# A change to a kernel

A Trainium2 kernel in raw Bass for eight cores. Each change is traced through the code before it is run; then its result is given, and at the end why.

## The inputs

From the reference program:

~~~python
kernel_name = 'mk_recurrent_d1_jaxref_2048_9d3a5e'
def setup_inputs(seed: int = 0):
    np.random.seed(seed)
    _w = jnp.asarray
    def _L0_attn_setup():
        import jax, jax.numpy as jnp
        import numpy as np
        D_HEAD = 64
        WINDOW = 64
        ROPE_BASE = 10000.0
        def _rope(x):
            L, d = (x.shape[-2], x.shape[-1])
            half = d // 2
            inv_freq = 1.0 / ROPE_BASE ** (jnp.arange(half, dtype=jnp.float32) / half)
            ang = jnp.arange(L, dtype=jnp.float32)[:, None] * inv_freq
            cos, sin = (jnp.cos(ang), jnp.sin(ang))
            x1, x2 = (x[..., :half], x[..., half:])
            return jnp.concatenate([x1 * cos - x2 * sin, x1 * sin + x2 * cos], axis=-1)
        key = jax.random.key(seed)
        ks = jax.random.split(key, 4)
        B, L, D, H = (4, 2048, 2048, 2048)
        nh = H // D_HEAD
        S = 16
        u = jax.random.normal(ks[0], (B, L, D), jnp.float32)
        Wqkv = jax.random.normal(ks[1], (3 * H, D), jnp.float32) / np.sqrt(D)
        bqkv = jnp.zeros((3 * H,), jnp.float32)
        Wo = jax.random.normal(ks[2], (D, H), jnp.float32) / np.sqrt(H)
        bo = jnp.zeros((D,), jnp.float32)
        sinks = jax.random.normal(ks[3], (nh, S, D_HEAD), jnp.float32) / np.sqrt(D_HEAD)
        return {'u': u, 'Wqkv': Wqkv, 'bqkv': bqkv, 'Wo': Wo, 'bo': bo, 'sinks': sinks}
    _L0_attn_in = _L0_attn_setup()
    def _L0_ffn_setup():
        import jax, jax.numpy as jnp
        import numpy as np
        HIDDEN = 2048
        INTER = 8192
        BATCH, LOCAL_SEQ = (2, 4096)
        key = jax.random.key(seed)
        k1, k2, k3 = jax.random.split(key, 3)
        h_shard = jax.random.normal(k1, (BATCH, LOCAL_SEQ, HIDDEN), dtype=jnp.float32)
        w_gate_up = jax.random.normal(k2, (2 * INTER, HIDDEN), dtype=jnp.float32) * 0.02
        w_down = jax.random.normal(k3, (HIDDEN, INTER), dtype=jnp.float32) * 0.02
        return {'h_shard': h_shard, 'w_gate_up': w_gate_up, 'w_down': w_down}
    _L0_ffn_in = _L0_ffn_setup()
    _d = {
        "L0_attn_u": _L0_attn_in["u"],
        "L0_attn_Wqkv": _L0_attn_in["Wqkv"],
        "L0_attn_bqkv": _L0_attn_in["bqkv"],
        "L0_attn_Wo": _L0_attn_in["Wo"],
        "L0_attn_bo": _L0_attn_in["bo"],
        "L0_attn_sinks": _L0_attn_in["sinks"],
        "L0_ffn_w_gate_up": _L0_ffn_in["w_gate_up"],
        "L0_ffn_w_down": _L0_ffn_in["w_down"],
    }
    _x0 = _d["L0_attn_u"]
    _d["L0_attn_u"] = jax.random.normal(jax.random.fold_in(jax.random.key(seed), 1), (2, 4096, 2048), dtype=_x0.dtype)
    del _x0
    return _d
~~~

## The kernel

This version passes the check below. Parts that the changes do not touch are left out, as marked.

~~~python
import numpy as np
from contextlib import ExitStack
import concourse.bass as bass
import concourse.mybir as mybir
from concourse.bass_utils import run_bass_kernel_spmd
F32 = mybir.dt.float32
BF16 = mybir.dt.bfloat16
AF = mybir.ActivationFunctionType
OP = mybir.AluOpType
B, L, D = 2, 4096, 2048
NCORE = 8
TOK = 1024
HALO = 64
EXT = TOK + 2 * HALO
NT = EXT // 128
DH = 64
NH = 32
NS = 16
NEG = 1.0e30
NQUAD = 8
WIN = 208
LAG = 6
NU = 128
NRING = 6
NGRP = 64
NBLK = 8
LAST_TICK = NU + LAG
M1, M3, M4, M7, M5, M2, M6 = range(7)
W_FFN = NQUAD * 6
W_OUT = W_FFN + NBLK * 24
W_ALL = W_OUT + 16
def w_group(i):
    return W_FFN + 24 * (i // 8) + 2 * (i % 8)
def w_down(b, op):
    return W_FFN + 24 * b + 16 + op
def build_program2():
    nc = bass.Bass("TRN2", target_bir_lowering=False)
    d_u = nc.dram_tensor("u_ext", [EXT, D], F32, kind="ExternalInput").ap()
    d_xt = nc.dram_tensor("x_feat", [D, TOK], F32, kind="ExternalInput").ap()
    d_wqkv = nc.dram_tensor("wqkv_pack", [48, 128, 2048], F32, kind="ExternalInput").ap()
    d_wo = nc.dram_tensor("wo_pack", [16, 128, 2048], F32, kind="ExternalInput").ap()
    d_wgu = nc.dram_tensor("wgu_pack", [128, 128, 2048], F32, kind="ExternalInput").ap()
    d_wd = nc.dram_tensor("wd_pack", [64, 128, 2048], F32, kind="ExternalInput").ap()
    d_bias = nc.dram_tensor("bias_pc", [128, 64], F32, kind="ExternalInput").ap()
    d_sinkt = nc.dram_tensor("sinks_t", [128, 16 * NS], F32, kind="ExternalInput").ap()
    d_sinkn = nc.dram_tensor("sinks_n", [NS, 2048], F32, kind="ExternalInput").ap()
    d_ck = nc.dram_tensor("ck", [128, EXT], F32, kind="ExternalInput").ap()
    d_sk = nc.dram_tensor("sk", [128, EXT], F32, kind="ExternalInput").ap()
    d_masks = nc.dram_tensor("masks", [128, 4 * 128], F32, kind="ExternalInput").ap()
    d_ident = nc.dram_tensor("ident", [128, 128], F32, kind="ExternalInput").ap()
    d_consts = nc.dram_tensor("consts", [128, 4], F32, kind="ExternalInput").ap()
    d_out = nc.dram_tensor("out", [D, TOK], F32, kind="ExternalOutput").ap()
    d_oscr = nc.dram_tensor("o_scr", [16, 128, TOK], BF16, kind="Internal").ap()
    with ExitStack() as glob:
        eg = glob.enter_context
        def sem(name):
            return eg(nc.semaphore(name))
        base = 16512
        def at(name, off, shape, dt):
            return nc.alloc_sbuf_tensor_at(name, shape, dt, offset=base + off)
        O_XN, O_RING, O_CONST, O_S, O_T = 0, 36864, 61440, 69632, 94208
        O_SNAP, O_G, O_H, O_GSB, O_X = 104448, 110592, 118784, 135168, 200704
        xn = at("xn", O_XN, [128, 16, EXT], BF16)
        ring = [at(f"ring{i}", O_RING + 4096 * i, [128, 2048], BF16) for i in range(NRING)]
        c0 = O_CONST
        bias = at("bias", c0, [128, 64], F32)
        ident = at("id_bf", c0 + 256, [128, 128], BF16)
        masks = at("masks_bf", c0 + 512, [128, 4, 2, 64], BF16)
# ... lines 69 to 88 left out
        st_k = [at("st_k0", O_G + 4096, [128, EXT], BF16), at("st_k1", O_X + 9088, [128, EXT], BF16)]
        ck_t = at("ck_t", O_H, [128, EXT], F32)
        sk_t = at("sk_t", O_H + 4608, [128, EXT], F32)
        st_v = [at(f"st_v{i}", O_H + 9216 + 2304 * i, [128, EXT], BF16) for i in range(2)]
        cq_t = at("cq_t", O_S + 16384, [128, TOK], F32)
        sq_t = at("sq_t", O_S + 20480, [128, TOK], F32)
        o_att = O_GSB
        q_bd = [at(f"q_bd{i}", o_att + 26176 * i, [128, 2, 16, 128], BF16) for i in range(2)]
        k_f = [at(f"k_f{i}", o_att + 8192 + 26176 * i, [128, 2, NT, 144], BF16) for i in range(2)]
        v_t = [at(f"v_t{i}", o_att + 13376 + 26176 * i, [128, NT, 256], BF16) for i in range(2)]
# ... lines 99 to 109 left out
        bank = [eg(nc.psum_tensor(f"bank{i}", [128, 512], F32)) for i in range(6)]
        sT = ExitStack()
        tbank = [sT.enter_context(nc.psum_tensor(f"tbank{i}", [128, 8, 128], BF16)) for i in range(2)]
        sT.close()
        bank += [eg(nc.psum_tensor(f"bank{i + 6}", [128, 512], F32)) for i in range(2)]
# ... lines 115 to 124 left out
        s_xt = sem("xn_turned")
# ... lines 126 to 128 left out
        s_w = [sem(f"w_loaded{i}") for i in range(NRING)]
        s_mm = sem("proj_done")
        s_rope = sem("rotated")
        s_comb = sem("rope_summed")
        s_vev = sem("v_evicted")
        s_ks = sem("sinks_copied")
        s_qst = [sem(f"q_staged{i}") for i in range(2)]
        s_kst = [sem(f"k_staged{i}") for i in range(2)]
        s_vt = [sem(f"v_turned{i}") for i in range(2)]
        s_e = [sem(f"e_copied{i}") for i in range(2)]
        s_sc = sem("scores_done")
        s_mk = sem("scores_masked")
# ... lines 141 to 145 left out
        s_pv = sem("pv_done")
# ... lines 147 to 164 left out
        s_add = sem("residual_added")
        s_out = [sem(f"out_stored{i}") for i in range(3)]
        QA, QB, KA, KB, V0, V1 = range(6)
        order0 = [(KA, 0), (KB, 0), (QA, 0), (QB, 0), (KA, 1), (KB, 1), (V0, 0), (V0, 1), (V1, 0),
                  (V1, 1), (QA, 1), (QB, 1), (KA, 2), (KB, 2), (V0, 2), (V1, 2)]
        order1 = [(QA, 0), (QB, 0), (QA, 1), (QB, 1), (KA, 0), (KB, 0), (KA, 1), (KB, 1), (KA, 2),
                  (KB, 2), (V0, 0), (V0, 1), (V0, 2), (V1, 0), (V1, 1), (V1, 2)]
        unit = [(g,) + x for g in range(NQUAD) for x in (order1 if g else order0)]
        is_v = [1 if x[1] >= V0 else 0 for x in unit]
        v_upto = [sum(is_v[:n + 1]) for n in range(len(unit))]
        qk_upto = [n + 1 - v_upto[n] for n in range(len(unit))]
        end_of = {}
        for n, (g, w, part) in enumerate(unit):
            end_of[g, w] = n
        NV = 6
        def span(w, part):
            return (HALO + 512 * part, 512) if w in (QA, QB) else (384 * part, 384)
        beside = [[] for _ in range(16 * NQUAD)]
        step = 0
        for n in range(16, 16 * NQUAD):
            if n < 20:
                continue
            g, k = n // 16, n % 16
            beside[n].append(step)
            step += 1
            if 2 <= g <= 5 and k == 8:
                beside[n].append(step)
                step += 1
        assert step == NU - 16
        def ticks_at(q):
            k = NU - 16 + q // 2
            return [k] if q % 2 == 0 and k < LAST_TICK else []
        def early(i):
            return i < 6
# ... lines 199 to 206 left out
        def act_n(j, x):
            return 4 * j + {"12": 1, "11": 2, "21": 3, "22": 4}[x]
        def pool_h(j):
            return 2 * (j + 1) + 2 * min(j + 1, 3)
        def pool_g(j, x):
            return pool_h(j - 1) + (1 if x == "11" else 2)
        def load_u(s, i):
            if i >= 4:
                s.wait_ge(s_xn, i - 3)
            s.dma_start(out=u_buf[i % 4][:], in_=d_u[i * 128:(i + 1) * 128, :]).then_inc(s_u[i % 4], 16)
        def stage_q(s, g, j):
            if j == 0:
                s.wait_ge(s_comb, 5 * g + (4 if g == 0 else 2))
                if g >= 2:
                    s.wait_ge(s_sc, 16 * (g - 1))
                if g <= 1:
                    s.wait_ge(s_zst, 3)
            for half in range(2):
                h, lo = j // 2, (j // 2) * 64 + half * 32
                s.dma_start(out=q_bd[g % 2][lo:lo + 32, j % 2, :, 64 * h:64 * h + 64],
                            in_=st_q[half][32 * j:32 * j + 32, :].rearrange("p (n q) -> p n q", n=16)
                            ).then_inc(s_qst[g % 2], 16)
        def stage_k(s, g, j):
            if j == 0:
                s.wait_ge(s_comb, 5 * g + 5)
                if g >= 2:
                    s.wait_ge(s_sc, 16 * (g - 1))
            for half in range(2):
                lo = (j // 2) * 64 + half * 32
                s.dma_start(out=k_f[g % 2][lo:lo + 32, j % 2, :, 0:128],
                            in_=st_k[half][32 * j:32 * j + 32, :].rearrange("p (t c) -> p t c", t=NT)
                            ).then_inc(s_kst[g % 2], 16)
        def turn_v(s, g, pp):
            s.wait_ge(s_vev, NV * g + ((5 + pp) if g == 0 else 3 * (pp + 1)))
            if g >= 2:
                s.wait_ge(s_pv, 16 * (g - 1))
            s.dma_start_transpose(out=v_t[g % 2][:, :, pp * 128:(pp + 1) * 128],
                                  in_=st_v[pp][:]).then_inc(s_vt[pp], 16)
        def copy_sinks(s, g):
            if g >= 2:
                s.wait_ge(s_pv, 16 * (g - 1))
            if g <= 1:
                s.wait_ge(s_zero, 1)
                s.wait_ge(s_msk, 48)
            s.dma_start(out=e_lo[g % 2][0:NS, :, :],
                        in_=sinkn[:, g * 256:(g + 1) * 256].unsqueeze(1).to_broadcast([NS, 8, 256])
                        ).then_inc(s_e[g % 2], 16)
            s.dma_start(out=e_hi[g % 2][112:128, :, :],
                        in_=sinkn[:, g * 256:(g + 1) * 256].unsqueeze(1).to_broadcast([NS, 8, 256])
                        ).then_inc(s_e[g % 2], 16)
        def copy_e(s, g):
            s.wait_ge(s_vt[0], 16 * (g + 1))
            s.wait_ge(s_vt[1], 16 * (g + 1))
            s.dma_start(out=e_lo[g % 2][16:80, :, :], in_=v_t[g % 2][0:64, 1:9, :]).then_inc(s_e[g % 2], 16)
            s.dma_start(out=e_hi[g % 2][48:112, :, :], in_=v_t[g % 2][64:128, 0:8, :]).then_inc(s_e[g % 2], 16)
        def turn_p(s, u):
            s.wait_ge(s_nm, u + 1)
            if u >= 6:
                s.wait_ge(s_pv, u - 5)
            s.dma_start_transpose(out=p_t[u % 6][:], in_=p_bf[u % 6][:]).then_inc(s_pt[u % 6], 16)
        def store_o(s, c):
            s.wait_ge(s_oev, 8 * (c + 1))
            s.dma_start(out=d_oscr[c], in_=o_buf[c % 2][:]).then_inc(s_ost[c % 2], 16)
        def tick_sync(s, k):
            if 0 <= k - 1 < NU:
                turn_p(s, k - 1)
            if k >= LAG + 9 and (k - LAG - 9) % 8 == 0:
                store_o(s, (k - LAG - 9) // 8)
        def run_sync(s):
            s.dma_start(out=consts[:], in_=d_consts).then_inc(s_cst, 16)
            load_u(s, 0)
            load_u(s, 1)
            s.dma_start(out=bias[:], in_=d_bias).then_inc(s_cst, 16)
            load_u(s, 2)
            s.wait_ge(s_u[2], 16)
            load_u(s, 3)
            s.dma_start(out=ck_t[:], in_=d_ck).then_inc(s_tab, 16)
            s.dma_start(out=sk_t[:], in_=d_sk).then_inc(s_tab, 16)
            for i in range(4, NT):
                load_u(s, i)
            for j in range(4):
                stage_q(s, 0, j)
            for j in range(4):
                stage_k(s, 0, j)
            copy_sinks(s, 0)
            turn_v(s, 0, 0)
            turn_v(s, 0, 1)
            copy_e(s, 0)
            for n in range(16, 16 * NQUAD):
                g, k = n // 16, n % 16
                for x in beside[n]:
                    tick_sync(s, x)
                if k in (5, 6, 7, 8):
                    stage_q(s, g, k - 5)
                if k in (11, 12, 13, 14):
                    stage_k(s, g, k - 11)
                if k == 9:
                    copy_sinks(s, g)
                if k == 15:
                    turn_v(s, g, 0)
                if k == 1 and g >= 2:
                    turn_v(s, g - 1, 1)
                if k == 3 and g >= 2:
                    copy_e(s, g - 1)
            for q in range(7 * NBLK):
                for k in ticks_at(q):
                    tick_sync(s, k)
                    if k == NU - 16:
                        turn_v(s, NQUAD - 1, 1)
                    if k == NU - 14:
                        copy_e(s, NQUAD - 1)
            store_o(s, 15)
            s.wait_ge(s_p, 7 * NGRP)
# ... lines 320 to 336 left out
        def load_w(p, w):
            o = w - NRING
            if o >= W_OUT:
                p.wait_ge(s_op, 2 * (o - W_OUT + 1))
            elif o >= W_FFN and (o - W_FFN) % 24 >= 16:
                b, op = (o - W_FFN) // 24, (o - W_FFN) % 24 - 16
                p.wait_ge(s_dn, 32 * b + 4 * (op + 1))
            elif o >= W_FFN:
                i = 8 * ((o - W_FFN) // 24) + ((o - W_FFN) % 24) // 2
                p.wait_ge(s_p, 7 * i + M2 + 1)
                p.wait_ge(s_ws, 5 * (i + 1))
            elif o >= 0:
                p.wait_ge(s_mm, end_of[o // 6, o % 6] + 1)
            if w >= W_OUT:
                src = d_wo[w - W_OUT]
            elif w >= W_FFN and (w - W_FFN) % 24 >= 16:
                src = d_wd[8 * ((w - W_FFN) // 24) + (w - W_FFN) % 24 - 16]
            elif w >= W_FFN:
                src = d_wgu[16 * ((w - W_FFN) // 24) + (w - W_FFN) % 24]
            else:
                src = d_wqkv[w]
            p.dma_start(out=ring[w % NRING][:], in_=src).then_inc(s_w[w % NRING], 16)
        def rope_sum(p, g, m, is_q, part):
            lo, ln = (512 * part, 512) if is_q else (384 * part, 384)
            st = st_q if is_q else st_k
            r = rot[4 * (m % 2):4 * (m % 2) + 4]
            p.wait_ge(s_rope, 2 * (m + 1))
            if g >= 1:
                p.wait_ge((s_qst if is_q else s_kst)[(g - 1) % 2], 128 * ((g - 1) // 2 + 1))
            p.tensor_tensor(st[0][:, lo:lo + ln], r[0][:, 0:ln], r[2][:, 0:ln], OP.subtract)
            p.tensor_tensor(st[1][:, lo:lo + ln], r[1][:, 0:ln], r[3][:, 0:ln], OP.add).then_inc(s_comb, 1)
        def lay_sinks(p, g):
            if g == 0:
                p.wait_ge(s_msk, 48)
            if g >= 2:
                p.wait_ge(s_sc, 16 * (g - 1))
            p.tensor_copy(k_f[g % 2][:, :, :, 128:144],
                          sinkt[:, 2 * g:2 * g + 2, :].unsqueeze(2).to_broadcast([128, 2, NT, NS])
                          ).then_inc(s_ks, 1)
        def norm_p(p, k):
            if 0 <= k - 1 < NU:
                u = k - 1
                p.wait_ge(s_rc, u + 1)
                p.tensor_tensor(p_bf[u % 6][:, 0:WIN], p_bf[u % 6][:, 0:WIN],
                                rinv[u % 3][:, 0:1].to_broadcast([128, WIN]), OP.mult)
                p.tensor_tensor(p_bf[u % 6][:, 304:512], p_bf[u % 6][:, 304:512],
                                rinv[u % 3][:, 1:2].to_broadcast([128, WIN]), OP.mult).then_inc(s_nm, 1)
        def group_pool(p, i, r):
# ... lines 385 to 391 left out
            if r in (M2, M6):
                x, sn, gt, ch, lo = ("11", snap3, gate[0], 0, 0) if r == M2 else ("22", snap1, gate[3], 1, 512)
                if up:
# ... lines 395 to 399 left out
                    if j % 4 == 0 and j >= 4:
                        p.wait_ge(s_dn, 32 * (j // 4))
                    if j == 0:
                        p.wait_ge(s_vt[0], 16 * NQUAD)
                        p.wait_ge(s_vt[1], 16 * NQUAD)
                    p.tensor_tensor(hid[:, 2 * (j % 4) + ch, lo:lo + 512], sn[:], gt[:], OP.mult).then_inc(s_hp, 1)
                elif early(i):
                    p.wait_ge(s_act, act_n(j, x))
# ... lines 408 to 411 left out
        def run_gpsimd(p):
# ... lines 413 to 442 left out
            rope_sum(p, 0, 4, False, 2)
            for w in (KA, KB, V0, V1):
                load_w(p, 6 + w)
            for n in range(16, 16 * NQUAD):
                g, k = n // 16, n % 16
                for x in beside[n]:
                    norm_p(p, x)
                if k in (2, 4):
# ... lines 451 to 457 left out
                if k == 11:
                    load_w(p, 6 * (g + 1) + KA)
                    load_w(p, 6 * (g + 1) + KB)
                if k == 14:
                    load_w(p, 6 * (g + 1) + V0)
                if k == 0 and g >= 2:
                    load_w(p, 6 * g + V1)
            load_w(p, 6 * NQUAD + V1)
            for b in range(NBLK):
                for i in range(8 * b, 8 * b + 8):
                    for r in range(7):
# ... lines 469 to 477 left out
        def turn_x(t, i):
            t.wait_ge(s_xn, i + 1)
            for hf in range(2):
                if i >= 1:
                    t.wait_ge(s_xt, 2 * (i - 1) + hf + 1)
                for kc in range(8):
                    c = (8 * hf + kc) * 128
                    ins = t.transpose(tbank[hf][:, kc, :], xn_bf[i % 2][:, c:c + 128], ident[:])
                ins.then_inc(s_tr, 1)
        def proj(t, n):
            g, w, part = unit[n]
            lo, ln = span(w, part)
            t.wait_ge(s_w[w], 16 * (g + 1))
            if n >= 4 and is_v[n - 4]:
                t.wait_ge(s_vev, v_upto[n - 4])
            elif n >= 4:
                t.wait_ge(s_rope, qk_upto[n - 4])
            if g == 0:
                t.wait_ge(s_xt, 2 * ((lo + ln + 127) // 128))
            for kc in range(16):
                ins = t.matmul(bank[n % 4][:, 0:ln], ring[w][:, kc * 128:(kc + 1) * 128],
                               xn[:, kc, lo:lo + ln], start=(kc == 0), stop=(kc == 15))
            ins.then_inc(s_mm, 1)
        def scores(t, u):
            g, pp, x = u // 16, (u // 8) % 2, u % 8
            if u >= 2:
                t.wait_ge(s_ex, u - 1)
            if u % 16 == 0:
                t.wait_ge(s_qst[g % 2], 128 * (g // 2 + 1))
                t.wait_ge(s_kst[g % 2], 128 * (g // 2 + 1))
                t.wait_ge(s_ks, g + 1)
            keys = k_f[g % 2][:, pp].rearrange("p t c -> p (t c)")
            for e in range(2):
                n = 2 * x + e
                k0 = 144 * x + 64 * e
                ins = t.matmul(bank[4 + u % 2][:, e * WIN:(e + 1) * WIN],
                               q_bd[g % 2][:, pp, n, :],
                               keys[:, k0:k0 + WIN], start=True, stop=True)
            ins.then_inc(s_sc, 1)
        def values(t, u):
# ... lines 518 to 522 left out
            else:
                t.wait_ge(s_xt, 2 * NT)
            if x == 0:
                t.wait_ge(s_vt[pp], 16 * (g + 1))
                t.wait_ge(s_e[g % 2], 64 * (g // 2 + 1))
            pt, o = p_t[u % 6], bank[6 + u % 2]
            t.matmul(o[:, 0:128], v_t[g % 2][:, x, cols], pt[:, 0, :], start=True, stop=False)
            t.matmul(o[:, 0:128], e_lo[g % 2][0:80, x, cols], pt[0:80, 1, :], start=False, stop=True)
            t.matmul(o[:, 128:256], v_t[g % 2][:, x + 1, cols], pt[:, 3, :], start=True, stop=False)
            t.matmul(o[:, 128:256], e_hi[g % 2][:, x, cols], pt[:, 2, :], start=False,
                     stop=True).then_inc(s_pv, 1)
        def tick_tensor(t, k):
            if k < NU:
                scores(t, k)
            if 0 <= k - LAG:
                values(t, k - LAG)
# ... lines 539 to 605 left out
        def run_tensor(t):
# ... lines 607 to 618 left out
            proj(t, 5)
            turn_x(t, 6)
            proj(t, 6)
            proj(t, 7)
            turn_x(t, 7)
            proj(t, 8)
            proj(t, 9)
            turn_x(t, 8)
            for n in range(10, 16):
                proj(t, n)
            for n in range(16, 16 * NQUAD):
                proj(t, n)
                for k in beside[n]:
                    tick_tensor(t, k)
# ... lines 633 to 642 left out
        def norm_stats(v, i):
            v.wait_ge(s_u[i % 4], 16 * (i // 4 + 1))
            for x in range(4):
                v.bn_stats(stats[:, i % 2, 6 * x:6 * x + 6], u_buf[i % 4][:, 512 * x:512 * (x + 1)])
            v.drain()
            v.bn_aggr(mv[:, i, :], stats[:, i % 2, :]).then_inc(s_mv, 1)
        def norm_apply(v, i):
            v.wait_ge(s_std, i + 1)
            v.reciprocal(rstd[:, i:i + 1], std[:, i:i + 1])
            v.drain()
            if i >= 2:
                v.wait_ge(s_tr, 2 * (i - 1))
            v.tensor_scalar(xn_bf[i % 2][:], u_buf[i % 4][:], mv[:, i, 0:1], rstd[:, i:i + 1],
                            OP.subtract, OP.mult).then_inc(s_xn, 1)
        def rotate(v, n):
            g, w, part = unit[n]
            lo, ln = span(w, part)
            second = w in (QB, KB)
            m = (qk_upto[n] - 1) // 2
            r = rot[4 * (m % 2) + (2 if second else 0):]
            if w in (QA, QB):
                ct, st = cq_t[:, 512 * part:512 * part + 512], sq_t[:, 512 * part:512 * part + 512]
                b = bias[:, 4 * g + w:4 * g + w + 1]
            else:
                ct, st = ck_t[:, lo:lo + ln], sk_t[:, lo:lo + ln]
                b = bias[:, 4 * g + w:4 * g + w + 1]
            if second:
                ct, st = st, ct
            v.wait_ge(s_mm, n + 1)
            if m >= 2:
                v.wait_ge(s_comb, m - 1)
            v.scalar_tensor_tensor(r[0][:, 0:ln], bank[n % 4][:, 0:ln], b, ct, OP.add, OP.mult)
            v.scalar_tensor_tensor(r[1][:, 0:ln], bank[n % 4][:, 0:ln], b, st, OP.add,
                                   OP.mult).then_inc(s_rope, 1)
        def tick_vector(v, k):
            if k < NU:
                x = k % 8
                v.wait_ge(s_sc, k + 1)
                mk = slice(0, 2) if x == 0 else slice(2, 4) if x == 7 else slice(1, 3)
                sb = bank[4 + k % 2]
                edge = bass.AP(tensor=sb[:].tensor, offset=0, ap=[[512, 128], [WIN, 2], [144, 2], [1, 64]])
                v.tensor_tensor(edge, edge, masks[:, mk, :, :], OP.add).then_inc(s_mk, 1)
                v.wait_ge(s_mk, k + 1)
                if k >= 3:
                    v.wait_ge(s_ex, k - 2)
                v.tensor_reduce(nmax[k % 3][:], sb[:, 0:2 * WIN].rearrange("p (e c) -> p e c", e=2),
                                mybir.AxisListType.X, OP.min).then_inc(s_mx, 1)
        def recip_vector(v, k):
            if 0 <= k - 1 < NU:
                u = k - 1
                v.wait_ge(s_ex, u + 1)
                if u >= 3:
                    v.wait_ge(s_nm, u - 2)
                v.reciprocal(rinv[u % 3][:], rsum[u % 3][:]).then_inc(s_rc, 1)
        def weight_sum(v, i, x):
            n1, n2 = ring[w_group(i) % NRING], ring[(w_group(i) + 1) % NRING]
            b11, b21, b12, b22 = n1[:, 0:1024], n1[:, 1024:2048], n2[:, 0:1024], n2[:, 1024:2048]
            in0, in1, op = [(b11, b22, OP.add), (b12, b22, OP.subtract), (b21, b11, OP.subtract),
                            (b21, b22, OP.add), (b11, b12, OP.add)][x]
            for w in (w_group(i), w_group(i) + 1):
                v.wait_ge(s_w[w % NRING], 16 * (w // NRING + 1))
            if i >= 1:
                v.wait_ge(s_p, 7 * (i - 1) + (M1, M3, M4, M7, M6)[x] + 1)
            else:
                v.wait_ge(s_comb, 5 * NQUAD)
            v.tensor_tensor(wsum[x][:], in0, in1, op).then_inc(s_ws, 1)
        def group_vector(v, i, r):
# ... lines 710 to 714 left out
            if r in (M5, M2):
# ... lines 716 to 722 left out
                if up:
                    gt = gate[1 if x1 == "12" else 2]
                    if early(i):
                        v.wait_ge(s_dv, names[i - 1, "g" + x1])
                    else:
                        v.wait_ge(s_act, act_n(j, x1))
                    if j == 0:
                        v.wait_ge(s_vt[0], 16 * NQUAD)
                        v.wait_ge(s_vt[1], 16 * NQUAD)
                    v.tensor_tensor(hid[:, half + ch, lo:lo + 512], bk[:], gt[:], OP.mult).then_inc(s_dv, 1)
            if r in (M5, M6):
                sn, bk, x = (snap3, a, "11") if r == M5 else (snap1, d, "22")
                v.wait_ge(s_dv, names[i, "t" if r == M5 else "u"])
                if r == M6:
                    v.wait_ge(s_p, 7 * i + M6 + 1)
                v.tensor_tensor(sn[:], bk[:], sn[:], OP.add).then_inc(s_dv, 1)
                if not up and early(i):
                    x1, gt, bk2 = ("12", gate[1], bb) if r == M5 else ("21", gate[2], c)
# ... lines 741 to 744 left out
        def run_vector(v):
# ... lines 746 to 768 left out
            rotate(v, 5)
            norm_stats(v, 7)
            norm_apply(v, 7)
            norm_stats(v, 8)
            norm_apply(v, 8)
            for n in range(10, 14):
                rotate(v, n)
            v.wait_ge(s_msk, 48)
            for n in range(16, 16 * NQUAD):
                g, k = n // 16, n % 16
                for x in beside[n]:
                    recip_vector(v, x)
                    tick_vector(v, x)
                if not is_v[n]:
                    rotate(v, n)
                if g == NQUAD - 1 and k == 10:
                    v.tensor_tensor(xs1[:], a11, a22, OP.add).then_inc(s_xs, 1)
                if g == NQUAD - 1 and k == 11:
                    v.tensor_tensor(xs2[:], a21, a22, OP.add).then_inc(s_xs, 1)
                if g == NQUAD - 1 and k == 12:
                    v.tensor_tensor(xs5[:], a11, a12, OP.add).then_inc(s_xs, 1)
                if g == NQUAD - 1 and k >= 14:
                    for x in range(3 * (k - 14), min(5, 3 * (k - 14) + 3)):
                        weight_sum(v, 0, x)
            v.wait_ge(s_mm, 16 * NQUAD)
            v.wait_ge(s_xs, 3)
            v.tensor_tensor(a12, a12, a22, OP.subtract).then_inc(s_xs, 1)
            v.tensor_tensor(a21, a21, a11, OP.subtract).then_inc(s_xs, 1)
# ... lines 797 to 836 left out
        def root(sc, i):
            sc.wait_ge(s_mv, i + 1)
            sc.activation(std[:, i:i + 1], mv[:, i, 1:2], AF.Sqrt, bias=consts[:, 0:1]).then_inc(s_std, 1)
        def evict_x(sc, i):
            for hf in range(2):
                sc.wait_ge(s_tr, 2 * i + hf + 1)
                sc.activation(xn[:, 8 * hf:8 * hf + 8, i * 128:(i + 1) * 128], tbank[hf][:],
                              AF.Copy).then_inc(s_xt, 1)
        def evict_v(sc, n):
            g, w, part = unit[n]
            pp = w - V0
            sc.wait_ge(s_mm, n + 1)
            if g >= 1:
                sc.wait_ge(s_vt[pp], 16 * g)
            sc.activation(st_v[pp][:, 384 * part:384 * part + 384], bank[n % 4][:, 0:384], AF.Identity,
                          bias=bias[:, 32 + 2 * g + pp:33 + 2 * g + pp]).then_inc(s_vev, 1)
        def tick_scalar(sc, k):
            if 0 <= k - LAG:
                u = k - LAG
                c, x = u // 8, u % 8
                sc.wait_ge(s_pv, u + 1)
                if c >= 2 and x == 0:
                    sc.wait_ge(s_ost[c % 2], 16 * (c // 2))
                src = bank[6 + u % 2][:, 0:256].rearrange("p (e h q) -> p e h q", e=2, h=2)
                for h in range(2):
                    dst = o_buf[c % 2][64 * h:64 * h + 64, 128 * x:128 * x + 128]
                    ins = sc.activation(dst.rearrange("p (e q) -> p e q", e=2),
                                        src[64 * h:64 * h + 64, :, h, :], AF.Copy)
                ins.then_inc(s_oev, 1)
            if k < NU:
                sb = bank[4 + k % 2]
                sc.wait_ge(s_mx, k + 1)
                if k >= 6:
                    sc.wait_ge(s_pt[k % 6], 16 * (k // 6))
                else:
                    sc.wait_ge(s_zero, 1)
                if k >= 3:
                    sc.wait_ge(s_rc, k - 2)
                sc.activation(p_bf[k % 6][:, 0:WIN], sb[:, 0:WIN], AF.Exp, bias=nmax[k % 3][:, 0:1],
                              scale=-1.0, accum_out=rsum[k % 3][:, 0:1])
                sc.activation(p_bf[k % 6][:, 304:512], sb[:, WIN:2 * WIN], AF.Exp, bias=nmax[k % 3][:, 1:2],
                              scale=-1.0, accum_out=rsum[k % 3][:, 1:2]).then_inc(s_ex, 1)
# ... lines 879 to 910 left out
        def gated(sc, i, x, gt, src):
            if early(i):
                n = act_n(i // 2, x)
                sc.activation(gt[:], src[:], AF.Tanh, scale=0.5).then_inc(s_th, 1)
                sc.wait_ge(s_th, n)
                sc.activation(gt[:], gt[:], AF.Identity, scale=0.5, bias=consts[:, 1:2]).then_inc(s_act, 1)
            else:
                sc.activation(gt[:], src[:], AF.Silu).then_inc(s_act, 1)
        def run_scalar(sc):
            sc.wait_ge(s_cst, 32)
            sc.activation(warm[:], consts[:, 0:1], AF.Sqrt)
            for i in range(6):
                root(sc, i)
                evict_x(sc, i)
            root(sc, 6)
            evict_x(sc, 6)
            root(sc, 7)
            evict_v(sc, 6)
            evict_v(sc, 7)
            evict_x(sc, 7)
            root(sc, 8)
            evict_v(sc, 8)
            evict_v(sc, 9)
            evict_x(sc, 8)
            evict_v(sc, 14)
            evict_v(sc, 15)
            for n in range(16, 16 * NQUAD):
                for k in beside[n]:
                    tick_scalar(sc, k)
                if is_v[n]:
                    evict_v(sc, n)
            for b in range(NBLK):
                for i in range(8 * b, 8 * b + 8):
                    for r in range(7):
                        group_scalar(sc, i, r)
                        for k in ticks_at(7 * i + r):
                            tick_scalar(sc, k)
            for oc in range(16):
                sc.wait_ge(s_acc, 32 * (NBLK - 1) + 4 * (oc // 2) + 3 + oc % 2)
                sc.activation(g_sb[:, oc, :], g_sb[:, oc, :], AF.Silu).then_inc(s_sg, 1)
# ... lines 951 to 956 left out
def _pack(w):
    n = w.shape[0] // 128
    return np.ascontiguousarray(w.reshape(n, 128, 16, 128).transpose(0, 3, 2, 1)).reshape(n, 128, 2048)
def _prep_inputs(L0_attn_u, L0_attn_Wqkv, L0_attn_bqkv, L0_attn_Wo, L0_attn_bo,
# ... lines 961 to 963 left out
    bqkv = np.asarray(L0_attn_bqkv, dtype=np.float32)
# ... lines 965 to 969 left out
    rows = []
# ... lines 971 to 975 left out
    rows = np.stack(rows)
# ... lines 977 to 984 left out
    bias_pc = np.zeros((128, 64), np.float32)
    for g in range(8):
        for w in range(4):
            bias_pc[:, 4 * g + w] = bqkv[rows[6 * g + w]]
        for pp in range(2):
            bias_pc[:, 32 + 2 * g + pp] = bqkv[rows[6 * g + 4 + pp]]
    bias_pc[:, 48:64] = bo.reshape(16, 128).T
    sinks_t = np.ascontiguousarray(sinks.reshape(16, 2, NS, DH).transpose(1, 3, 0, 2)).reshape(128, 16 * NS)
    sinks_n = np.ascontiguousarray(sinks.transpose(1, 0, 2)).reshape(NS, 2048)
# ... lines 994 to 999 left out
    def rope_tables(pos):
        ang = (inv32[:, None] * pos.astype(np.float32)).astype(np.float32)
        c = np.cos(ang.astype(np.float64)).astype(np.float32)
        sn = np.sin(ang.astype(np.float64)).astype(np.float32)
        return np.ascontiguousarray(np.tile(c, (4, 1))), np.ascontiguousarray(np.tile(sn, (4, 1)))
# ... lines 1005 to 1007 left out
    def edges(m):
        return np.concatenate([m[:, 0:64], m[:, 128:192]], axis=1)
    in_maps = []
    for c in range(NCORE):
# ... lines 1012 to 1014 left out
        lo, hi = max(0, start - HALO), min(L, start + TOK + HALO)
        u_ext[lo - (start - HALO):hi - (start - HALO)] = u[b, lo:hi]
        ck, sk = rope_tables(np.clip(start - HALO + np.arange(EXT), 0, L - 1))
        first, last = band.copy(), band.copy()
# ... lines 1019 to 1023 left out
        in_maps.append(dict(
            u_ext=u_ext, x_feat=np.ascontiguousarray(u[b, start:start + TOK].T),
            wqkv_pack=wqkv_pack, wo_pack=wo_pack, wgu_pack=wgu_pack, wd_pack=wd_pack,
            bias_pc=bias_pc, sinks_t=sinks_t, sinks_n=sinks_n, ck=ck, sk=sk,
            masks=np.ascontiguousarray(masks), ident=ident, consts=consts,
        ))
    return in_maps
def kernel(L0_attn_u, L0_attn_Wqkv, L0_attn_bqkv, L0_attn_Wo, L0_attn_bo,
           L0_attn_sinks, L0_ffn_w_gate_up, L0_ffn_w_down):
    in_maps = _prep_inputs(L0_attn_u, L0_attn_Wqkv, L0_attn_bqkv, L0_attn_Wo,
                           L0_attn_bo, L0_attn_sinks, L0_ffn_w_gate_up,
                           L0_ffn_w_down)
    nc = build_program2()
    res = run_bass_kernel_spmd(nc, in_maps, core_ids=list(range(NCORE)))
    out = np.empty((B, L, D), np.float32)
    for c in range(NCORE):
        b, q4 = c // 4, c % 4
        out[b, q4 * TOK:(q4 + 1) * TOK] = res.results[c]["out"].T
    return out
~~~

## The check

Each version is built for the chip and then run in the instruction-level simulator with its race detector on. The run must end, and the outputs must be finite and agree with the reference within bounds. A version can fail by a data race, a semaphore race, a deadlock, NaN or inf, wrong values, a read of memory that it has not written, or a refusal by the build. The simulator fills memory that was never written with NaN and refuses most reads of bytes that still belong to an earlier tile. The race detector takes semaphore waits and drains, with what follows from them, as order. Queue order serves between TensorE's matmuls and transposes, except in the row-tile case below; on another engine it does not order a compute instruction's write after an earlier compute instruction's read, whatever the distance. It also counts as data races, when nothing orders them, two engines on one PSUM bank and 32-partition quadrant, reads included; two matmuls from different row tiles of one tiling mode into one bank and quadrant; and two Pool instructions in which different Q7 cores both read or both write the same 16 partitions, the cores being counted from each operand's start partition. A wait on an engine's compute instruction covers its earlier compute instructions. Most reads of SBUF or PSUM bytes last written under another tensor's name are refused, padding included.

## Change 1, to the kernel above

~~~diff
--- before.py
+++ after.py
@@ -18,6 +18,7 @@
 NS = 16
 NEG = 1.0e30
 NQUAD = 8
+UQ = 15
 WIN = 208
 LAG = 6
 NU = 128
@@ -42,6 +43,7 @@
     d_wgu = nc.dram_tensor("wgu_pack", [128, 128, 2048], F32, kind="ExternalInput").ap()
     d_wd = nc.dram_tensor("wd_pack", [64, 128, 2048], F32, kind="ExternalInput").ap()
     d_bias = nc.dram_tensor("bias_pc", [128, 64], F32, kind="ExternalInput").ap()
+    d_bv = nc.dram_tensor("bias_v", [1, 2048], F32, kind="ExternalInput").ap()
     d_sinkt = nc.dram_tensor("sinks_t", [128, 16 * NS], F32, kind="ExternalInput").ap()
     d_sinkn = nc.dram_tensor("sinks_n", [NS, 2048], F32, kind="ExternalInput").ap()
     d_ck = nc.dram_tensor("ck", [128, EXT], F32, kind="ExternalInput").ap()
@@ -62,6 +64,7 @@
         O_SNAP, O_G, O_H, O_GSB, O_X = 104448, 110592, 118784, 135168, 200704
         xn = at("xn", O_XN, [128, 16, EXT], BF16)
         ring = [at(f"ring{i}", O_RING + 4096 * i, [128, 2048], BF16) for i in range(NRING)]
+        ring_v = at("ring_v", O_RING + 4 * 4096, [128, 2, 2048], BF16)
         c0 = O_CONST
         bias = at("bias", c0, [128, 64], F32)
         ident = at("id_bf", c0 + 256, [128, 128], BF16)
@@ -89,7 +92,7 @@
         st_k = [at("st_k0", O_G + 4096, [128, EXT], BF16), at("st_k1", O_X + 9088, [128, EXT], BF16)]
         ck_t = at("ck_t", O_H, [128, EXT], F32)
         sk_t = at("sk_t", O_H + 4608, [128, EXT], F32)
-        st_v = [at(f"st_v{i}", O_H + 9216 + 2304 * i, [128, EXT], BF16) for i in range(2)]
+        vb = [at(f"vb{i}", O_H + 9216 + 1024 * i, [128, 256], F32) for i in range(2)]
         cq_t = at("cq_t", O_S + 16384, [128, TOK], F32)
         sq_t = at("sq_t", O_S + 20480, [128, TOK], F32)
         o_att = O_GSB
@@ -134,7 +137,7 @@
         s_ks = sem("sinks_copied")
         s_qst = [sem(f"q_staged{i}") for i in range(2)]
         s_kst = [sem(f"k_staged{i}") for i in range(2)]
-        s_vt = [sem(f"v_turned{i}") for i in range(2)]
+        s_vb = [sem(f"v_bias_loaded{i}") for i in range(2)]
         s_e = [sem(f"e_copied{i}") for i in range(2)]
         s_sc = sem("scores_done")
         s_mk = sem("scores_masked")
@@ -165,10 +168,10 @@
         s_add = sem("residual_added")
         s_out = [sem(f"out_stored{i}") for i in range(3)]
         QA, QB, KA, KB, V0, V1 = range(6)
-        order0 = [(KA, 0), (KB, 0), (QA, 0), (QB, 0), (KA, 1), (KB, 1), (V0, 0), (V0, 1), (V1, 0),
-                  (V1, 1), (QA, 1), (QB, 1), (KA, 2), (KB, 2), (V0, 2), (V1, 2)]
+        order0 = [(KA, 0), (KB, 0), (QA, 0), (QB, 0), (KA, 1), (KB, 1), (V0, 0), (V0, 1), (V0, 2),
+                  (QA, 1), (QB, 1), (KA, 2), (KB, 2), (V0, 3), (V0, 4)]
         order1 = [(QA, 0), (QB, 0), (QA, 1), (QB, 1), (KA, 0), (KB, 0), (KA, 1), (KB, 1), (KA, 2),
-                  (KB, 2), (V0, 0), (V0, 1), (V0, 2), (V1, 0), (V1, 1), (V1, 2)]
+                  (KB, 2), (V0, 0), (V0, 1), (V0, 2), (V0, 3), (V0, 4)]
         unit = [(g,) + x for g in range(NQUAD) for x in (order1 if g else order0)]
         is_v = [1 if x[1] >= V0 else 0 for x in unit]
         v_upto = [sum(is_v[:n + 1]) for n in range(len(unit))]
@@ -176,20 +179,20 @@
         end_of = {}
         for n, (g, w, part) in enumerate(unit):
             end_of[g, w] = n
-        NV = 6
+            if w == V0:
+                end_of[g, V1] = n
+        NV = 5
         def span(w, part):
             return (HALO + 512 * part, 512) if w in (QA, QB) else (384 * part, 384)
-        beside = [[] for _ in range(16 * NQUAD)]
+        beside = [[] for _ in range(UQ * NQUAD)]
         step = 0
-        for n in range(16, 16 * NQUAD):
-            if n < 20:
-                continue
-            g, k = n // 16, n % 16
-            beside[n].append(step)
-            step += 1
-            if 2 <= g <= 5 and k == 8:
-                beside[n].append(step)
-                step += 1
+        for g, many in zip(range(1, NQUAD), (12, 17, 17, 17, 17, 16, 16)):
+            first = 4 if g == 1 else 0
+            for k in range(first, UQ):
+                upto = many * (k + 1 - first) // (UQ - first)
+                while step < sum((12, 17, 17, 17, 17, 16, 16)[:g - 1]) + upto:
+                    beside[UQ * g + k].append(step)
+                    step += 1
         assert step == NU - 16
         def ticks_at(q):
             k = NU - 16 + q // 2
@@ -236,12 +239,11 @@
                 s.dma_start(out=k_f[g % 2][lo:lo + 32, j % 2, :, 0:128],
                             in_=st_k[half][32 * j:32 * j + 32, :].rearrange("p (t c) -> p t c", t=NT)
                             ).then_inc(s_kst[g % 2], 16)
-        def turn_v(s, g, pp):
-            s.wait_ge(s_vev, NV * g + ((5 + pp) if g == 0 else 3 * (pp + 1)))
+        def load_vb(s, g):
             if g >= 2:
-                s.wait_ge(s_pv, 16 * (g - 1))
-            s.dma_start_transpose(out=v_t[g % 2][:, :, pp * 128:(pp + 1) * 128],
-                                  in_=st_v[pp][:]).then_inc(s_vt[pp], 16)
+                s.wait_ge(s_vev, NV * (g - 1))
+            s.dma_start(out=vb[g % 2][:], in_=d_bv[:, 256 * g:256 * g + 256].to_broadcast([128, 256])
+                        ).then_inc(s_vb[g % 2], 16)
         def copy_sinks(s, g):
             if g >= 2:
                 s.wait_ge(s_pv, 16 * (g - 1))
@@ -255,8 +257,7 @@
                         in_=sinkn[:, g * 256:(g + 1) * 256].unsqueeze(1).to_broadcast([NS, 8, 256])
                         ).then_inc(s_e[g % 2], 16)
         def copy_e(s, g):
-            s.wait_ge(s_vt[0], 16 * (g + 1))
-            s.wait_ge(s_vt[1], 16 * (g + 1))
+            s.wait_ge(s_vev, NV * (g + 1))
             s.dma_start(out=e_lo[g % 2][16:80, :, :], in_=v_t[g % 2][0:64, 1:9, :]).then_inc(s_e[g % 2], 16)
             s.dma_start(out=e_hi[g % 2][48:112, :, :], in_=v_t[g % 2][64:128, 0:8, :]).then_inc(s_e[g % 2], 16)
         def turn_p(s, u):
@@ -282,6 +283,8 @@
             load_u(s, 3)
             s.dma_start(out=ck_t[:], in_=d_ck).then_inc(s_tab, 16)
             s.dma_start(out=sk_t[:], in_=d_sk).then_inc(s_tab, 16)
+            load_vb(s, 0)
+            load_vb(s, 1)
             for i in range(4, NT):
                 load_u(s, i)
             for j in range(4):
@@ -289,11 +292,9 @@
             for j in range(4):
                 stage_k(s, 0, j)
             copy_sinks(s, 0)
-            turn_v(s, 0, 0)
-            turn_v(s, 0, 1)
             copy_e(s, 0)
-            for n in range(16, 16 * NQUAD):
-                g, k = n // 16, n % 16
+            for n in range(UQ, UQ * NQUAD):
+                g, k = n // UQ, n % UQ
                 for x in beside[n]:
                     tick_sync(s, x)
                 if k in (5, 6, 7, 8):
@@ -302,18 +303,14 @@
                     stage_k(s, g, k - 11)
                 if k == 9:
                     copy_sinks(s, g)
-                if k == 15:
-                    turn_v(s, g, 0)
-                if k == 1 and g >= 2:
-                    turn_v(s, g - 1, 1)
-                if k == 3 and g >= 2:
+                if k == 10 and g + 1 < NQUAD:
+                    load_vb(s, g + 1)
+                if k == 2 and g >= 2:
                     copy_e(s, g - 1)
             for q in range(7 * NBLK):
                 for k in ticks_at(q):
                     tick_sync(s, k)
-                    if k == NU - 16:
-                        turn_v(s, NQUAD - 1, 1)
-                    if k == NU - 14:
+                    if k == NU - 15:
                         copy_e(s, NQUAD - 1)
             store_o(s, 15)
             s.wait_ge(s_p, 7 * NGRP)
@@ -400,8 +397,7 @@
                     if j % 4 == 0 and j >= 4:
                         p.wait_ge(s_dn, 32 * (j // 4))
                     if j == 0:
-                        p.wait_ge(s_vt[0], 16 * NQUAD)
-                        p.wait_ge(s_vt[1], 16 * NQUAD)
+                        p.wait_ge(s_vev, NV * NQUAD)
                     p.tensor_tensor(hid[:, 2 * (j % 4) + ch, lo:lo + 512], sn[:], gt[:], OP.mult).then_inc(s_hp, 1)
                 elif early(i):
                     p.wait_ge(s_act, act_n(j, x))
@@ -443,8 +439,8 @@
             rope_sum(p, 0, 4, False, 2)
             for w in (KA, KB, V0, V1):
                 load_w(p, 6 + w)
-            for n in range(16, 16 * NQUAD):
-                g, k = n // 16, n % 16
+            for n in range(UQ, UQ * NQUAD):
+                g, k = n // UQ, n % UQ
                 for x in beside[n]:
                     norm_p(p, x)
                 if k in (2, 4):
@@ -458,10 +454,10 @@
                 if k == 11:
                     load_w(p, 6 * (g + 1) + KA)
                     load_w(p, 6 * (g + 1) + KB)
-                if k == 14:
-                    load_w(p, 6 * (g + 1) + V0)
                 if k == 0 and g >= 2:
+                    load_w(p, 6 * g + V0)
                     load_w(p, 6 * g + V1)
+            load_w(p, 6 * NQUAD + V0)
             load_w(p, 6 * NQUAD + V1)
             for b in range(NBLK):
                 for i in range(8 * b, 8 * b + 8):
@@ -486,17 +482,27 @@
                 ins.then_inc(s_tr, 1)
         def proj(t, n):
             g, w, part = unit[n]
-            lo, ln = span(w, part)
             t.wait_ge(s_w[w], 16 * (g + 1))
             if n >= 4 and is_v[n - 4]:
                 t.wait_ge(s_vev, v_upto[n - 4])
             elif n >= 4:
                 t.wait_ge(s_rope, qk_upto[n - 4])
-            if g == 0:
-                t.wait_ge(s_xt, 2 * ((lo + ln + 127) // 128))
-            for kc in range(16):
-                ins = t.matmul(bank[n % 4][:, 0:ln], ring[w][:, kc * 128:(kc + 1) * 128],
-                               xn[:, kc, lo:lo + ln], start=(kc == 0), stop=(kc == 15))
+            if w == V0:
+                t.wait_ge(s_w[V1], 16 * (g + 1))
+                tiles = range(2 * part, min(2 * part + 2, NT))
+                if g == 0:
+                    t.wait_ge(s_xt, 2 * (tiles[-1] + 1))
+                for x, i in enumerate(tiles):
+                    for kc in range(16):
+                        ins = t.matmul(bank[n % 4][:, 256 * x:256 * x + 256], xn[:, kc, 128 * i:128 * i + 128],
+                                       ring_v[:, :, kc * 128:(kc + 1) * 128], start=(kc == 0), stop=(kc == 15))
+            else:
+                lo, ln = span(w, part)
+                if g == 0:
+                    t.wait_ge(s_xt, 2 * ((lo + ln + 127) // 128))
+                for kc in range(16):
+                    ins = t.matmul(bank[n % 4][:, 0:ln], ring[w][:, kc * 128:(kc + 1) * 128],
+                                   xn[:, kc, lo:lo + ln], start=(kc == 0), stop=(kc == 15))
             ins.then_inc(s_mm, 1)
         def scores(t, u):
             g, pp, x = u // 16, (u // 8) % 2, u % 8
@@ -523,7 +529,7 @@
             else:
                 t.wait_ge(s_xt, 2 * NT)
             if x == 0:
-                t.wait_ge(s_vt[pp], 16 * (g + 1))
+                t.wait_ge(s_vev, NV * (g + 1))
                 t.wait_ge(s_e[g % 2], 64 * (g // 2 + 1))
             pt, o = p_t[u % 6], bank[6 + u % 2]
             t.matmul(o[:, 0:128], v_t[g % 2][:, x, cols], pt[:, 0, :], start=True, stop=False)
@@ -619,14 +625,13 @@
             proj(t, 5)
             turn_x(t, 6)
             proj(t, 6)
+            turn_x(t, 7)
             proj(t, 7)
-            turn_x(t, 7)
             proj(t, 8)
-            proj(t, 9)
             turn_x(t, 8)
-            for n in range(10, 16):
+            for n in range(9, UQ):
                 proj(t, n)
-            for n in range(16, 16 * NQUAD):
+            for n in range(UQ, UQ * NQUAD):
                 proj(t, n)
                 for k in beside[n]:
                     tick_tensor(t, k)
@@ -674,6 +679,16 @@
             v.scalar_tensor_tensor(r[0][:, 0:ln], bank[n % 4][:, 0:ln], b, ct, OP.add, OP.mult)
             v.scalar_tensor_tensor(r[1][:, 0:ln], bank[n % 4][:, 0:ln], b, st, OP.add,
                                    OP.mult).then_inc(s_rope, 1)
+        def evict_v(v, n):
+            g, w, part = unit[n]
+            nt = min(2, NT - 2 * part)
+            v.wait_ge(s_mm, n + 1)
+            v.wait_ge(s_vb[g % 2], 16 * (g // 2 + 1))
+            if g >= 2:
+                v.wait_ge(s_pv, 16 * (g - 1))
+            v.tensor_tensor(v_t[g % 2][:, 2 * part:2 * part + nt, :],
+                            bank[n % 4][:, 0:256 * nt].rearrange("p (t c) -> p t c", t=nt),
+                            vb[g % 2][:].unsqueeze(1).to_broadcast([128, nt, 256]), OP.add).then_inc(s_vev, 1)
         def tick_vector(v, k):
             if k < NU:
                 x = k % 8
@@ -726,9 +741,6 @@
                         v.wait_ge(s_dv, names[i - 1, "g" + x1])
                     else:
                         v.wait_ge(s_act, act_n(j, x1))
-                    if j == 0:
-                        v.wait_ge(s_vt[0], 16 * NQUAD)
-                        v.wait_ge(s_vt[1], 16 * NQUAD)
                     v.tensor_tensor(hid[:, half + ch, lo:lo + 512], bk[:], gt[:], OP.mult).then_inc(s_dv, 1)
             if r in (M5, M6):
                 sn, bk, x = (snap3, a, "11") if r == M5 else (snap1, d, "22")
@@ -769,17 +781,24 @@
             rotate(v, 5)
             norm_stats(v, 7)
             norm_apply(v, 7)
+            evict_v(v, 6)
             norm_stats(v, 8)
             norm_apply(v, 8)
-            for n in range(10, 14):
+            evict_v(v, 7)
+            evict_v(v, 8)
+            for n in range(9, 13):
                 rotate(v, n)
+            evict_v(v, 13)
+            evict_v(v, 14)
             v.wait_ge(s_msk, 48)
-            for n in range(16, 16 * NQUAD):
-                g, k = n // 16, n % 16
+            for n in range(UQ, UQ * NQUAD):
+                g, k = n // UQ, n % UQ
                 for x in beside[n]:
                     recip_vector(v, x)
                     tick_vector(v, x)
-                if not is_v[n]:
+                if is_v[n]:
+                    evict_v(v, n)
+                else:
                     rotate(v, n)
                 if g == NQUAD - 1 and k == 10:
                     v.tensor_tensor(xs1[:], a11, a22, OP.add).then_inc(s_xs, 1)
@@ -790,7 +809,7 @@
                 if g == NQUAD - 1 and k >= 14:
                     for x in range(3 * (k - 14), min(5, 3 * (k - 14) + 3)):
                         weight_sum(v, 0, x)
-            v.wait_ge(s_mm, 16 * NQUAD)
+            v.wait_ge(s_mm, UQ * NQUAD)
             v.wait_ge(s_xs, 3)
             v.tensor_tensor(a12, a12, a22, OP.subtract).then_inc(s_xs, 1)
             v.tensor_tensor(a21, a21, a11, OP.subtract).then_inc(s_xs, 1)
@@ -842,14 +861,6 @@
                 sc.wait_ge(s_tr, 2 * i + hf + 1)
                 sc.activation(xn[:, 8 * hf:8 * hf + 8, i * 128:(i + 1) * 128], tbank[hf][:],
                               AF.Copy).then_inc(s_xt, 1)
-        def evict_v(sc, n):
-            g, w, part = unit[n]
-            pp = w - V0
-            sc.wait_ge(s_mm, n + 1)
-            if g >= 1:
-                sc.wait_ge(s_vt[pp], 16 * g)
-            sc.activation(st_v[pp][:, 384 * part:384 * part + 384], bank[n % 4][:, 0:384], AF.Identity,
-                          bias=bias[:, 32 + 2 * g + pp:33 + 2 * g + pp]).then_inc(s_vev, 1)
         def tick_scalar(sc, k):
             if 0 <= k - LAG:
                 u = k - LAG
@@ -919,26 +930,12 @@
         def run_scalar(sc):
             sc.wait_ge(s_cst, 32)
             sc.activation(warm[:], consts[:, 0:1], AF.Sqrt)
-            for i in range(6):
+            for i in range(NT):
                 root(sc, i)
                 evict_x(sc, i)
-            root(sc, 6)
-            evict_x(sc, 6)
-            root(sc, 7)
-            evict_v(sc, 6)
-            evict_v(sc, 7)
-            evict_x(sc, 7)
-            root(sc, 8)
-            evict_v(sc, 8)
-            evict_v(sc, 9)
-            evict_x(sc, 8)
-            evict_v(sc, 14)
-            evict_v(sc, 15)
-            for n in range(16, 16 * NQUAD):
+            for n in range(UQ, UQ * NQUAD):
                 for k in beside[n]:
                     tick_scalar(sc, k)
-                if is_v[n]:
-                    evict_v(sc, n)
             for b in range(NBLK):
                 for i in range(8 * b, 8 * b + 8):
                     for r in range(7):
@@ -986,8 +983,6 @@
     for g in range(8):
         for w in range(4):
             bias_pc[:, 4 * g + w] = bqkv[rows[6 * g + w]]
-        for pp in range(2):
-            bias_pc[:, 32 + 2 * g + pp] = bqkv[rows[6 * g + 4 + pp]]
     bias_pc[:, 48:64] = bo.reshape(16, 128).T
     sinks_t = np.ascontiguousarray(sinks.reshape(16, 2, NS, DH).transpose(1, 3, 0, 2)).reshape(128, 16 * NS)
     sinks_n = np.ascontiguousarray(sinks.transpose(1, 0, 2)).reshape(NS, 2048)
@@ -1024,7 +1019,7 @@
         in_maps.append(dict(
             u_ext=u_ext, x_feat=np.ascontiguousarray(u[b, start:start + TOK].T),
             wqkv_pack=wqkv_pack, wo_pack=wo_pack, wgu_pack=wgu_pack, wd_pack=wd_pack,
-            bias_pc=bias_pc, sinks_t=sinks_t, sinks_n=sinks_n, ck=ck, sk=sk,
+            bias_pc=bias_pc, bias_v=bqkv[None, 4096:6144].copy(), sinks_t=sinks_t, sinks_n=sinks_n, ck=ck, sk=sk,
             masks=np.ascontiguousarray(masks), ident=ident, consts=consts,
         ))
     return in_maps
~~~

### Trace

1. Hunks in order.
 - `UQ = 15`: units per quad, formerly 16.
 - `d_bv`: new DRAM input [1, 2048].
 - `ring_v`: new SBUF name at `O_RING + 4 * 4096`, [128, 2, 2048] BF16.
 - `vb` replaces `st_v` at `O_H + 9216`.
 - `s_vb` replaces `s_vt`.
 - `order0`/`order1`: five V units instead of six; `end_of[g, V1]` is set; `NV = 5`.
 - `beside`: ticks spread 12, 17, 17, 17, 17, 16, 16.
 - `load_vb` replaces `turn_v`; `copy_e` waits on `s_vev`, and its call sites move.
 - Pool: the `hid` wait becomes `s_vev`; V0 and V1 loads move to k == 0.
 - `proj`: the V branch has `xn` stationary and `ring_v` moving, two 256-column groups in one bank.
 - `values`: waits on `s_vev`.
 - Tensor prologue reordered.
 - `evict_v` moves from Scalar to Vector and writes `v_t` directly.
 - Vector's `hid` write loses its `s_vt` waits.
 - Host: `bias_v` added, V columns of `bias_pc` dropped.

2. Tick count. 12+17*4+16*2 = 112 = NU - 16, so the assert holds. With g = 1, first = 4: k = 4 gives 12*1//11 = 1, k = 14 gives 12. With g = 2, k = 0 gives 1 and k = 14 gives 17. Every quad ends at its total.

3. Is `scores` starved by the new spread? u = 16 falls in g = 2 (steps 12..28), after `stage_k(s, 1, ...)`. u = 80 is the first step of g = 6, and all of quad 5's staging was issued at k ≤ 14 of g = 5. u = 96 opens g = 7 likewise. In no case does the printed staging come after the tick that needs it.

4. Is `values` starved by the moved `copy_e`? For g - 1 it is issued at k == 2 of quad g, waiting `s_vev >= 5*g`, which the last `evict_v` of quad g - 1 supplies. `values(16)` runs at step 22, inside g = 2 at k = 9 (17*10//15 = 11). `values(96)` runs at step 102, g = 7, k = 6. For quad 7, `copy_e` is at tick 113 and `values(112)` at tick 118. All come later than the copy.

5. Does `evict_v` wait on a tick behind it? For g = 2 it needs `s_pv >= 16`: `values(15)` is at tick 21, upto 10, so k = 8, while V units begin at k = 10. For g = 5, `s_pv >= 64` is tick 69, the seventh step of quad 5, k = 6. For g = 7, `s_pv >= 96` is tick 101, k = 5. `copy_sinks` at k = 9 of g = 2 also needs 16, available at k = 8. No cycle is formed by the printed lines.

6. Prologue. proj(6) is V0 part 0: tiles 0, 1, `s_xt >= 4`. proj(7): tiles 2, 3, `s_xt >= 8`. proj(8): tiles 4, 5, `s_xt >= 12`. Units 13 and 14 are parts 3 (tiles 6, 7) and 4 (tile 8, `s_xt >= 18`). Vector puts `evict_v(v, 6)` after `norm_apply(v, 7)`; proj(6) depends on turn_x up to 6 in the Tensor queue, hence on `s_xn >= 7`, already given. turn_x(8) needs `s_xn >= 9`, from `norm_apply(v, 8)`, which stands before `evict_v(v, 7)`. proj(10) waits `v_upto[6]` = 1, given by `evict_v(v, 6)`. Consistent.

7. `vb`. `load_vb(0)` and `(1)` fill both slots; g = 2 waits `s_vev >= 5`, all five reads of slot 0. `evict_v` waits `16 * (g // 2 + 1)` on its parity's semaphore. Each slot has at most one outstanding load, so no other increment meets the wait. The bytes end at O_H + 11264, inside the 4608 bytes that `st_v` used.

8. PSUM: two groups share bank n % 4, columns 0..255 then 256..511. The Trainium skill says the first matmul's flag clears the written-bits of the whole bank but not data. The x = 0 group has all 16 products in before the x = 1 group starts, so its sums stay. The bank is 2 KiB and the output 512 fp32, which fits. The Vector add has one PSUM input, one SBUF input and an SBUF output: legal.

9. Weight refills. At k == 0 of g ≥ 2, `load_w(p, 6 * g + V0)` has o = 6*(g-1) + 4 and waits `s_mm >= end_of[g-1, V0] + 1` = 15*g; V1 has the same value by the new `end_of` line. For w = 52, 53 the wait is 120. The matmuls reading both slots are finished by then, and proj waits both `s_w[V0]` and `s_w[V1]`. The order is covered.

10. Removed waits on `hid`. Pool now waits `s_vev >= 40`. Vector wrote `v_t` itself and no DMA reads `st_v` any more. Vector's j = 0 writes hit chunks 0 and 1 if `half` is 0 there (that line is left out); `vb` bytes lie in chunks 4 and 5. The lines between are partly left out, so ordering of the later chunks is not judged.

11. Who writes `ring_v`? The declaration is `ring_v = at("ring_v", O_RING + 4 * 4096, [128, 2, 2048], BF16)`: bytes O_RING + 16384 to O_RING + 24576 per partition. `ring[4]` and `ring[5]` are `at(f"ring{i}", O_RING + 4096 * i, ...)`: exactly those bytes under the names `ring4`, `ring5`. The only write printed is `p.dma_start(out=ring[w % NRING][:], in_=src)`, which the diff does not touch; for w = 4 and 5 it goes under `ring4` and `ring5`. The new read is `ring_v[:, :, kc * 128:(kc + 1) * 128]`.

12. Does that alias pass? Addresses and values are right: block 0 is `ring4`, block 1 is `ring5`, so the moving operand is 256 weight columns. But the check refuses most reads of bytes last written under another tensor's name. At proj(6), kc = 0, the bytes were last written as `ring4`/`ring5`, and nothing writes `ring_v` before the read; semaphore waits do not change the owning name. Could an omitted line load it? The first loads are in the left-out part of `run_gpsimd`, which has no changed line within it, and the unchanged code cannot name `ring_v`, a name introduced by this diff. So no hidden line does it.

13. Is something met sooner? Units 0 to 5 read `ring[w]` as before. `d_bv[...].to_broadcast([128, 256])` is a repeated DMA source, and the Trainium skill allows a source to repeat. The [128, 2, 128] moving operand against a [128, 256] output has equal element counts; the skill does not say how the builder treats the shape difference, a small chance of a build refusal.

14. Weighing. The order of loads, evictions, copies and ticks holds on the printed lines. The `ring_v` read is certain on every schedule and arises at the seventh projection unit. The forecast is a refused read of bytes belonging to another tensor's name.

Verdict before the run: it reads memory that it has not written, or goes out of bounds (chance of passing: 6 in 100).

### Result

The version read memory that it had not written, or went out of bounds.

~~~text
RuntimeError: Attempt to read data for sbuf tensor ring_v_50 (id: 13) accessed memory that's potentially conflicting with
  - ring4_48 (line 62, 
~~~

## Trying a fix

Step 12 found this fault: `ring_v_50` is the new read in `proj`, and `ring4_48` names the DMA's last write to its bytes. The message is cut after `line 62`. Slots 4 and 5 need one name for writes and reads; views of `ring_v` keep the 256-column operand.

~~~diff
--- before.py
+++ after.py
@@ -64,6 +64,7 @@
         O_SNAP, O_G, O_H, O_GSB, O_X = 104448, 110592, 118784, 135168, 200704
         xn = at("xn", O_XN, [128, 16, EXT], BF16)
-        ring = [at(f"ring{i}", O_RING + 4096 * i, [128, 2048], BF16) for i in range(NRING)]
+        ring = [at(f"ring{i}", O_RING + 4096 * i, [128, 2048], BF16) for i in range(4)]
         ring_v = at("ring_v", O_RING + 4 * 4096, [128, 2, 2048], BF16)
+        ring += [ring_v[:, i, :] for i in range(2)]
         c0 = O_CONST
         bias = at("bias", c0, [128, 64], F32)
~~~

Loads and all later uses of slots 4 and 5 now carry the name `ring_v`, at unchanged addresses and with `NRING` entries. The printed uses only slice, which a view permits; a left-out use needing a tensor handle could fail. The refusal came at the first V unit, so it may hide a later fault: early writes to `v_t` or `vb` over left-out buffers, or an FFN wait. Passing is likelier than not. Chance of passing: 72 in 100.

The patched version read memory that it had not written, or went out of bounds.

~~~text
RuntimeError: Attempt to read data for sbuf tensor ws3_75 (id: 38) accessed memory that's potentially conflicting with
  - rot3_89 (line 62, 
~~~

### A second try, on top of the first

The first fault is gone: `ring_v` is now read, and another fault that it hid shows. The message refuses a read of `ws3_75`, likely `wsum[3]`, over bytes last written as `rot3_89`; it is cut after `line 62`. `weight_sum(v, 0, x)` supplies group 0's sums at `k >= 14` of the last quad. Its range gives x = 0, 1, 2 at k = 14 and x = 3, 4 at k = 15. Since `UQ = 15`, `k = n % UQ` ends at 14, so sums 3 and 4 are never written for i = 0. Group 1's `weight_sum` calls can likely supply the missing `s_ws` counts, hence a refused read. The repair is to issue all five at k = 14. Starting at k = 13 would also do, but would move three sums earlier.

~~~diff
--- before.py
+++ after.py
@@ -809,5 +809,5 @@
                     v.tensor_tensor(xs5[:], a11, a12, OP.add).then_inc(s_xs, 1)
                 if g == NQUAD - 1 and k >= 14:
-                    for x in range(3 * (k - 14), min(5, 3 * (k - 14) + 3)):
+                    for x in range(5):
                         weight_sum(v, 0, x)
             v.wait_ge(s_mm, UQ * NQUAD)
~~~

All five sums now run once at k = 14, after the last `evict_v`, in the old order, and `s_ws` reaches 5 for group 0. Their waits on `s_w` and `s_comb` are those that x = 0 already passed, so no new deadlock appears. The other printed tests on k stay at 14 or below. What remains is a race or wrong value in the left-out feed-forward and output lines, which neither failed run reached conclusively. Chance of passing: 80 in 100.

The patched version passed the check.

The run confirms both hunks together, in the simulator only. The `ring_v` hunk also ran alone, in the first try, and removed the first refusal; the `range(5)` hunk was not tested alone. The `ring_v` hunk only quiets the name check: addresses and waits stay. The `range(5)` hunk cures a real omission, giving group 0 all five sums. It gives up spreading them over two units; starting at k = 13 would keep that. That group 1's calls supplied the missing `s_ws` counts is a guess resting on left-out lines.

## Why change 1 failed

Two rules decide. The stated check refuses most reads of bytes last written under another tensor's name. Before the change each ring slot was loaded and read through the same `ring` entry, so the rule was met. For that fault only the checker objects: the code puts the right weights at those addresses, and `proj` waits on `s_w[w]` and `s_w[V1]` before reading.

The second rule is that a value must be written before its reader, whatever loop index gates the write. With 16 units to a quad, the old loop reached the index that made sums 3 and 4. The change shortened the period and left that unchanged branch behind. Here the program itself is wrong: by the message, the read of `ws3` would take bytes last written as `rot3`, not group 0's weight sum.

No chip run is shown.

The trace in hindsight. The forecast was right about the first refusal. Steps 11 and 12 decided it, and both hold. Step 1 is wrong in one detail: it says that the V0 and V1 loads move to k == 0, but `load_w(p, 6 * g + V1)` already stood there, and only V0's load moved. Step 12 reasoned past the left-out first loads in `run_gpsimd`, and the message bears it out. Step 13's doubt about the [128, 2, 128] operand closes, since the patched version keeps that shape and passed.

One fault was missed, the loss of two of group 0's five weight sums. Step 2 recounted the ticks for the new period, and no step recounted the unchanged `k >= 14` branch. It surfaced only once the first refusal was gone, so curing the predicted fault alone did not make the version pass.

To carry over. When a change declares a second tensor over bytes that existing code still loads under another name, find the write under the new name before its first read; slices of one tensor satisfy this check. When a loop's period shrinks, recount every branch keyed to its last indices, unchanged lines included.
